# A change to a kernel

A Trainium2 kernel in Tile for eight cores. Each change is traced through the code before it is run; then its result is given, and at the end why.

## The inputs

From the reference program:

~~~python
kernel_name = 'mk_vit_tower_cls_d1_tok_img512_r4_3752cc'
~~~

The reference program's inputs, by name, type and shape, before any split over the cores:

~~~text
x: bfloat16 [64, 2, 104, 104]
cls_tok: bfloat16 [1, 1, 128]
L0_tok_gamma: bfloat16 [10, 104, 104]
L0_tok_beta: bfloat16 [10, 104, 104]
L0_tok_W: bfloat16 [128, 10, 8, 8]
L0_tok_b: bfloat16 [128]
L0_attn_Wq: bfloat16 [64, 128]
L0_attn_Wk: bfloat16 [64, 128]
L0_attn_Wv: bfloat16 [128, 128]
L0_attn_Wgk1: bfloat16 [16, 128]
L0_attn_Wgk2: bfloat16 [64, 16]
L0_attn_bgk2: bfloat16 [64]
L0_attn_gnorm_w: bfloat16 [32]
L0_attn_Wg: bfloat16 [128, 128]
L0_attn_Wo: bfloat16 [128, 128]
L0_ffn_router_w: bfloat16 [128, 8]
L0_ffn_w1: bfloat16 [8, 128, 512]
L0_ffn_b1: bfloat16 [8, 512]
L0_ffn_w2: bfloat16 [8, 512, 128]
L0_ffn_b2: bfloat16 [8, 128]
L0_ffn_gamma: bfloat16 [8, 128]
L0_ffn_beta: bfloat16 [8, 128]
~~~

## The kernel

This version passes the check below. Lines that stand in the diff are not repeated here, as marked.

~~~python
import concourse.bass as bass
from concourse import mybir
from contextlib import ExitStack
BF = mybir.dt.bfloat16
F32 = mybir.dt.float32
U32 = mybir.dt.uint32
AF = mybir.ActivationFunctionType
OP = mybir.AluOpType
# ... lines 9 to 16 stand in the diff
def input_shard_spec():
    return {"x": (ALLAX, None, None, None)}
def kernel(tc, ins, outs):
    nc = tc.nc
    out = outs[0]
    with ExitStack() as st:
        cpool = st.enter_context(tc.sbuf_pool(name="const", bufs=1))
        wpool = st.enter_context(tc.sbuf_pool(name="work", bufs=2))
        pp = st.enter_context(tc.psum_pool(name="pp", bufs=2))
        def ctile(shape, dt, name):
            return cpool.tile(shape, dt, name=name)
        def ts(o, i, s1, s2, o0, o1=OP.bypass):
            nc.vector.tensor_scalar(o, i, s1, s2, o0, o1)
        nc.scalar.preload_act_table_set("natural_log_exp_and_others")
        x = ins["x"]
# ... lines 32 to 48 stand in the diff
            for g, (dr, dw) in enumerate(shifts):
                p0 = 64 * bh + 8 * g
# ... lines 51 to 74 stand in the diff
        wk = ldw("wk", [64, 128], ins["L0_attn_Wk"][:, :])
        wv = ldw("wv", [128, 128], ins["L0_attn_Wv"][:, :])
        wg = ldw("wg", [128, 128], ins["L0_attn_Wg"][:, :])
        wo = ldw("wo", [128, 128], ins["L0_attn_Wo"][:, :])
# ... lines 79 to 107 stand in the diff
        oh = ctile([128, NB], F32, "oh")
        nc.gpsimd.memset(oh[:], 1.0)
        nc.gpsimd.affine_select(out=oh[:], in_=oh[:], pattern=[[-16, NB]], compare_op=OP.is_ge, fill=0.0, base=0, channel_multiplier=1)
        nc.gpsimd.affine_select(out=oh[:], in_=oh[:], pattern=[[16, NB]], compare_op=OP.is_ge, fill=0.0, base=15, channel_multiplier=-1)
        cen = ctile([128, 128], BF, "cen")
        nc.gpsimd.memset(cen[:], -1.0 / 128)
        nc.gpsimd.affine_select(out=cen[:], in_=cen[:], pattern=[[-1, 128]], compare_op=OP.not_equal, fill=127.0 / 128, base=0, channel_multiplier=1)
        mask = ctile([HC, 3, HC], BF, "mask")
        nc.gpsimd.memset(mask[:], 1.0)
        for blk in (0, 2):
            nc.gpsimd.affine_select(out=mask[:, blk], in_=mask[:, blk], pattern=[[1, HC]], compare_op=OP.is_ge, fill=0.0, base=0, channel_multiplier=-1)
        jm = ctile([128, 128], BF, "jm")
        nc.gpsimd.memset(jm[:], 1.0 / 128)
        j32 = ctile([128, 128], BF, "j32")
# ... lines 122 to 128 stand in the diff
        nc.gpsimd.memset(onesn[:], 1.0 / NPIX)
        voh = ctile([128, 72], BF, "voh")
        nc.gpsimd.memset(voh[:], 0.0)
        nc.gpsimd.memset(voh[:].rearrange("p (a b) -> p a b", b=9)[:, :, 0:1], 1.0 / 128)
        eps = {}
        for v in (1e-7, 1e-5, 1e-6):
            eps[v] = ctile([128, 1], F32, "eps%d" % len(eps))
            nc.vector.memset(eps[v][:], v)
        onec = ctile([128, 1], F32, "onec")
        nc.vector.memset(onec[:], 1.0)
        wre = wtok[:].rearrange("e (g c i j) -> e c j g i", g=5, c=2, j=8)
        for c in range(2):
            for o in (0, 64):
                dst = wc[:, :, c, o:o + 40].rearrange("e j (g i) -> e j g i", g=5)
                if c:
                    nc.vector.tensor_copy(dst, wre[:, c])
                else:
                    nc.scalar.copy(dst, wre[:, c])
        wT = ctile([104, 8, 2, 128], BF, "wT")
        for half in range(2):
            p = pp.tile([104, 8, 128], BF, name="pwt", tag="a%d" % half)
            for k in range(8):
                nc.tensor.transpose(p[:, k], wc[:, 4 * half + k // 2, k % 2], ident[:])
            dst = wT[:, 4 * half:4 * half + 4].rearrange("p j c e -> p (j c) e")
            if half:
                nc.vector.tensor_copy(dst, p[:])
            else:
                nc.scalar.copy(dst, p[:])
        gi = ctile([128, 3], U32, "gi")
        ts(gi[:, 0:1], pi[:], 3, 7, OP.logical_shift_right, OP.bitwise_and)
        ts(gi[:, 1:2], pi[:], 7, None, OP.bitwise_and)
        gf = ctile([128, 2], F32, "gf")
        nc.vector.tensor_copy(gf[:], gi[:, 0:2])
        pm = ctile([128, 8], F32, "pm")
        gc, ic = gf[:, 0:1], gf[:, 1:2]
        ts(pm[:, 4:5], gc, 1.0, None, OP.is_equal)
        nc.vector.scalar_tensor_tensor(pm[:, 0:1], gc, 3.0, pm[:, 4:5], OP.is_equal, OP.add)
        ts(pm[:, 5:6], gc, 2.0, None, OP.is_equal)
        nc.vector.scalar_tensor_tensor(pm[:, 1:2], gc, 4.0, pm[:, 5:6], OP.is_equal, OP.add)
        ts(pm[:, 6:7], ic, 4.0, None, OP.is_lt)
        nc.vector.scalar_tensor_tensor(pm[:, 2:3], gc, 3.0, pm[:, 6:7], OP.is_ge, OP.mult)
        nc.vector.tensor_tensor(pm[:, 4:5], pm[:, 4:5], pm[:, 5:6], OP.add)
        nc.vector.scalar_tensor_tensor(pm[:, 3:4], ic, 4.0, pm[:, 4:5], OP.is_ge, OP.mult)
        keep = ctile([128, 4], F32, "keep")
        ts(keep[:], pm[:, 0:4], -1.0, 1.0, OP.mult, OP.add)
        aw = ctile([128, 13], F32, "aw")
        nc.vector.memset(aw[:], 2.0)
        em = ctile([128, 2], F32, "em")
        ts(em[:, 0:1], ic, 0.0, None, OP.is_equal)
        ts(em[:, 1:2], ic, 7.0, None, OP.is_equal)
# ... lines 179 to 189 stand in the diff
        E = ctile([128, 2, 2, 13], F32, "E")
        for s, src in enumerate((xs, xq)):
            nc.vector.tensor_reduce(R[:, s], src[:], AX.X, OP.add)
            for q, o in enumerate((0, 100)):
                nc.vector.tensor_reduce(E[:, q, s], src[:, :, o:o + 4], AX.X, OP.add)
        nc.vector.tensor_tensor(E[:, 0], E[:, 0], E[:, 1], OP.add)
        nc.vector.scalar_tensor_tensor(E[:, 0], R[:], 2.0, E[:, 0], OP.mult, OP.subtract)
        nc.vector.tensor_tensor(E[:, 0], E[:, 0], aw[:].unsqueeze(1).broadcast_to([128, 2, 13]), OP.mult)
        nc.vector.tensor_tensor(R[:], R[:], E[:, 0], OP.add)
        V = ctile([128, 2], F32, "V")
        nc.vector.tensor_reduce(V[:], R[:], AX.X, OP.add)
        Vb = ctile([128, 2, NB], F32, "Vb")
        nc.vector.tensor_tensor(Vb[:], oh[:].unsqueeze(1).broadcast_to([128, 2, NB]), V[:].unsqueeze(2).broadcast_to([128, 2, NB]), OP.mult)
        pst = pp.tile([128, 2, NB], F32, name="pst", tag="a0")
        nc.tensor.matmul(pst[:].rearrange("p s b -> p (s b)"), lhsT=onesn[:], rhs=Vb[:].rearrange("p s b -> p (s b)"), start=True, stop=True)
        mom = ctile([128, 2, NB], F32, "mom")
        nc.vector.tensor_copy(mom[:], pst[:])
        tv = ctile([128, NB], F32, "tv")
        nc.vector.tensor_tensor(tv[:], mom[:, 0], mom[:, 0], OP.mult)
        nc.vector.tensor_tensor(tv[:], mom[:, 1], tv[:], OP.subtract)
        trs = ctile([128, NB], F32, "trs")
        nc.scalar.activation(trs[:], tv[:], AF.Ln, bias=eps[1e-7][:])
        nc.scalar.activation(trs[:], trs[:], AF.Exp, scale=-0.5)
        nmr = ctile([128, NB], F32, "nmr")
        nc.vector.scalar_tensor_tensor(nmr[:], mom[:, 0], -1.0, trs[:], OP.mult, OP.mult)
        zt = xt[:].rearrange("p (b r) w -> p b r w", b=4)
# ... lines 216 to 230 stand in the diff
        nc.vector.tensor_copy(tokbf[:], tokb[:])
        Bs = ctile([128, 169], F32, "Bs")
        nc.scalar.activation(Bs[:], pB[:].rearrange("p a b -> p (a b)"), AF.Identity, bias=tokbf[:])
        def tr(src, rows, tag):
            cols = src.free_size()
            p = pp.tile([128, 128], BF, name="trp", tag=tag, bufs=4 if tag == "m" else 2)
            nc.tensor.transpose(p[:cols, :rows], src, ident[:rows, :rows])
            return p[:cols, :rows]
        def padT(src, name, scale, tag):
            t = ctile([128, 4, 32], BF, name)
            nc.gpsimd.memset(t[:], 0.0)
            p = tr(src, 64, tag)
            ts(t[:, :, 0:16], p.rearrange("e (h k) -> e h k", h=4), scale, None, OP.mult)
            return t[:].rearrange("e h k -> e (h k)")
        wgk2T = ctile([16, 64], BF, "wgk2T")
        nc.vector.tensor_copy(wgk2T[:], tr(wgk2[:], 64, "a0"))
        wgkT = ctile([128, 4, 32], BF, "wgkT")
        nc.gpsimd.memset(wgkT[:], 0.0)
        p = pp.tile([128, 64], F32, name="pgk", tag="a0")
        nc.tensor.matmul(p[:], lhsT=wgk1[:], rhs=wgk2T[:], start=True, stop=True)
        nc.vector.tensor_copy(wgkT[:, :, 0:16], p[:].rearrange("e (h k) -> e h k", h=4))
        wgkTf = wgkT[:].rearrange("e h k -> e (h k)")
        bgkf = ctile([128, 1], F32, "bgkf")
        nc.vector.tensor_copy(bgkf[:], bgk[:])
        wqT = padT(wq[:], "wqT", 0.25, "m")
        wkT = padT(wk[:], "wkT", 1.0, "m")
        wvT = ctile([128, 128], BF, "wvT")
        nc.vector.tensor_copy(wvT[:], tr(wv[:], 128, "m"))
        wgT = ctile([128, 128], BF, "wgT")
        nc.vector.tensor_copy(wgT[:], tr(wg[:], 128, "m"))
        gnf = ctile([128, 1], F32, "gnf")
# ... lines 262 to 280 stand in the diff
            ts(bb[32:40], bb[32:40], bm[32:40], None, OP.subtract)
            bT = ctile([128, 40], F32, "bT")
            nc.vector.tensor_copy(bT[:], tr(bb[:], 40, "m"))
            gsel = ctile([8, 8, 128], BF, "gsel")
            nc.vector.tensor_tensor(gsel[:], fgb[:, 0].unsqueeze(1).broadcast_to([8, 8, 128]),
                                    ident[0:8, 0:8].unsqueeze(2).broadcast_to([8, 8, 128]), OP.mult)
# ... lines 287 to 473 stand in the diff
                    if f % 2:
                        yield
                if prev is not None:
                    second(e - 1, prev)
                    yield
# ... lines 479 to 543 stand in the diff
~~~

## The check

Each version is built for the chip and then run in the instruction-level simulator with its race detector on. The run must end, and the outputs must be finite and agree with the reference within bounds. A version can fail by a data race, a semaphore race, a deadlock, NaN or inf, wrong values, a read of memory that it has not written, or a refusal by the build. The simulator fills memory that was never written with NaN and refuses most reads of bytes that still belong to an earlier tile. Tile gives a tile its slot at its first write; tiles of one tag take their slots in the order in which the code first writes them, while other ready work may be reordered; a deadlock over slots is found when the kernel is built.

## Change 1, to the kernel above

~~~diff
--- before.py
+++ after.py
@@ -9,8 +9,9 @@
 AX = mybir.AxisListType
 NB = 8
 T = 170
-C2 = 2 * T
-NCH = 4
+CHUNKS = ((0, 1, 2), (4, 5, 6), (3, 7))
+NCH = len(CHUNKS)
+CM = 3 * T
 HC = 85
 NPIX = 10 * 104 * 104
 ALLAX = ("core_a", "core_b", "hbm")
@@ -32,17 +33,12 @@
         xt = ctile([104, 104, 104], BF, "xt")
         nc.vector.memset(xt[0:40, 0, :], 0.0)
         nc.vector.memset(xt[64:104, 103, :], 0.0)
-        dmae = [nc.sync, nc.scalar]
-        nd = [0]
-        def dma(o, i, **kw):
-            nd[0] += 1
-            dmae[nd[0] % 2].dma_start(out=o, in_=i, **kw)
         wtok = ctile([128, 640], BF, "wtok")
-        dma(wtok[:], ins["L0_tok_W"].rearrange("e c i j -> e (c i j)"))
-        gb = ctile([40, 2, 26, 104], BF, "gb")
-        def dma_gb(s_, nm):
-            for g in range(5):
-                dma(gb[8 * g:8 * g + 8, s_], ins[nm][2 * g:2 * g + 2].rearrange("c (q i) w -> i (c q) w", i=8))
+        nc.scalar.dma_start(out=wtok[:], in_=ins["L0_tok_W"].rearrange("e c i j -> e (c i j)"))
+        gam = wpool.tile([40, 26, 104], BF, name="gam", tag="A")
+        bet = wpool.tile([40, 26, 104], BF, name="bet", tag="A")
+        def dma_gb(eng, t, nm, g):
+            eng.dma_start(out=t[8 * g:8 * g + 8], in_=ins[nm][2 * g:2 * g + 2].rearrange("c (q i) w -> i (c q) w", i=8))
         xfl = x.rearrange("b c h w -> (b c h w)")
         shifts = [(0, 0), (4, -4), (4, 4), (-4, -4), (-4, 4)]
         def dma_x(bh):
@@ -51,24 +47,26 @@
                 qa = 1 if (dr < 0 and bh == 0) else 0
                 qb = 103 if (dr > 0 and bh == 1) else 104
                 base = (bh * 104 + qa) * 832 + dr * 104 + dw
-                dma(xt[p0:p0 + 8, qa:qb, :], xfl[base:base + (qb - qa) * 832].rearrange("(q i w) -> i q w", i=8, w=104))
+                nc.sync.dma_start(out=xt[p0:p0 + 8, qa:qb, :], in_=xfl[base:base + (qb - qa) * 832].rearrange("(q i w) -> i q w", i=8, w=104))
                 wd, ws = max(0, -dw), max(0, dw)
                 if qa:
-                    dma(xt[p0 + 4:p0 + 8, 0, wd:wd + 100], x[0, 0, 0:4, ws:ws + 100])
+                    nc.sync.dma_start(out=xt[p0 + 4:p0 + 8, 0, wd:wd + 100], in_=x[0, 0, 0:4, ws:ws + 100])
                 if qb == 103:
-                    dma(xt[p0:p0 + 4, 103, wd:wd + 100], x[NB - 1, 1, 100:104, ws:ws + 100])
-        dma_gb(0, "L0_tok_gamma")
-        xs = wpool.tile([128, 13, 104], BF, name="xs", tag="hid", bufs=4)
-        dma(xs[:], x.rearrange("b c (k r) w -> (b c k) r w", r=13))
+                    nc.sync.dma_start(out=xt[p0:p0 + 4, 103, wd:wd + 100], in_=x[NB - 1, 1, 100:104, ws:ws + 100])
+        for g in range(5):
+            dma_gb(nc.scalar if g % 2 else nc.sync, gam, "L0_tok_gamma", g)
+        xs = wpool.tile([128, 13, 104], BF, name="xs", tag="hid", bufs=2)
+        nc.scalar.dma_start(out=xs[:], in_=x.rearrange("b c (k r) w -> (b c k) r w", r=13))
         dma_x(0)
-        dma_gb(1, "L0_tok_beta")
+        for g in range(5):
+            dma_gb(nc.sync, bet, "L0_tok_beta", g)
         dma_x(1)
-        def ldw(name, shape, src):
+        def ldw(name, shape, src, eng=nc.gpsimd):
             t = ctile(shape, BF, name)
-            nc.gpsimd.dma_start(out=t[:], in_=src)
+            eng.dma_start(out=t[:], in_=src)
             return t
+        tokb = ldw("tokb", [128, 1], ins["L0_tok_b"].rearrange("(e a) -> e a", a=1))
         cls = ldw("cls", [128, 1], ins["cls_tok"].rearrange("a b e -> e (a b)"))
-        tokb = ldw("tokb", [128, 1], ins["L0_tok_b"].rearrange("(e a) -> e a", a=1))
         wgk1 = ldw("wgk1", [16, 128], ins["L0_attn_Wgk1"][:, :])
         wgk2 = ldw("wgk2", [64, 16], ins["L0_attn_Wgk2"][:, :])
         wq = ldw("wq", [64, 128], ins["L0_attn_Wq"][:, :])
@@ -79,29 +77,30 @@
         bgk = ctile([128, 1], BF, "bgk")
         nc.vector.memset(bgk[:], 0.0)
         gnw = ctile([128, 1], BF, "gnw")
-        rw = ctile([128, 8], BF, "rw")
         for h in range(4):
-            nc.scalar.dma_start(out=bgk[32 * h:32 * h + 16, :], in_=ins["L0_attn_bgk2"][16 * h:16 * h + 16].rearrange("(e a) -> e a", a=1))
+            nc.sync.dma_start(out=bgk[32 * h:32 * h + 16, :], in_=ins["L0_attn_bgk2"][16 * h:16 * h + 16].rearrange("(e a) -> e a", a=1))
             nc.sync.dma_start(out=gnw[32 * h:32 * h + 32, :], in_=ins["L0_attn_gnorm_w"].rearrange("(e a) -> e a", a=1))
-        nc.scalar.dma_start(out=rw[:], in_=ins["L0_ffn_router_w"][:, :])
-        bb = ctile([40, 128], BF, "bb")
-        nc.scalar.dma_start(out=bb[0:32], in_=ins["L0_ffn_b1"].rearrange("e (k f) -> (e k) f", f=128))
-        nc.scalar.dma_start(out=bb[32:40], in_=ins["L0_ffn_b2"][:, :])
-        fgb = ctile([8, 2, 128], BF, "fgb")
-        nc.sync.dma_start(out=fgb[:, 0], in_=ins["L0_ffn_gamma"][:, :])
-        nc.sync.dma_start(out=fgb[:, 1], in_=ins["L0_ffn_beta"][:, :])
         w2 = ctile([128, 32, 128], BF, "w2")
-        w2d = ins["L0_ffn_w2"].rearrange("e (k f) d -> f (e k) d", f=128)
-        for i in range(2):
-            nc.sync.dma_start(out=w2[:, 16 * i:16 * i + 16], in_=w2d[:, 16 * i:16 * i + 16])
         w1 = ctile([128, 8, 512], BF, "w1")
-        w1d = ins["L0_ffn_w1"].rearrange("e d f -> d e f")
-        for i in range(2):
-            nc.scalar.dma_start(out=w1[:, 4 * i:4 * i + 4], in_=w1d[:, 4 * i:4 * i + 4])
+        def late_loads():
+            t = {}
+            t["rw"] = ldw("rw", [128, 8], ins["L0_ffn_router_w"][:, :], nc.sync)
+            t["bb"] = bb = ctile([40, 128], BF, "bb")
+            nc.sync.dma_start(out=bb[0:32], in_=ins["L0_ffn_b1"].rearrange("e (k f) -> (e k) f", f=128))
+            nc.sync.dma_start(out=bb[32:40], in_=ins["L0_ffn_b2"][:, :])
+            t["fgb"] = fgb = ctile([8, 2, 128], BF, "fgb")
+            nc.sync.dma_start(out=fgb[:, 0], in_=ins["L0_ffn_gamma"][:, :])
+            nc.sync.dma_start(out=fgb[:, 1], in_=ins["L0_ffn_beta"][:, :])
+            w2d = ins["L0_ffn_w2"].rearrange("e (k f) d -> f (e k) d", f=128)
+            w1d = ins["L0_ffn_w1"].rearrange("e d f -> d e f")
+            for i in range(2):
+                nc.sync.dma_start(out=w2[:, 16 * i:16 * i + 16], in_=w2d[:, 16 * i:16 * i + 16])
+                nc.sync.dma_start(out=w1[:, 4 * i:4 * i + 4], in_=w1d[:, 4 * i:4 * i + 4])
+            return t
         ident = ctile([128, 128], BF, "ident")
         nc.gpsimd.memset(ident[:], 0.0)
         nc.gpsimd.affine_select(out=ident[:], in_=ident[:], pattern=[[-1, 128]], compare_op=OP.not_equal, fill=1.0, base=0, channel_multiplier=1)
-        wc = wpool.tile([128, 8, 2, 104], BF, name="wc", tag="A")
+        wc = wpool.tile([128, 8, 2, 104], BF, name="wc", tag="hid", bufs=2)
         nc.gpsimd.memset(wc[:, :, :, 40:64], 0.0)
         pi = ctile([128, 1], U32, "pi")
         nc.gpsimd.iota(pi[:], pattern=[[0, 1]], base=0, channel_multiplier=1)
@@ -122,7 +121,7 @@
         nc.gpsimd.memset(j32[:], 0.0)
         for h in range(4):
             nc.gpsimd.memset(j32[32 * h:32 * h + 32, 32 * h:32 * h + 32], 1.0 / 32)
-        rst = ctile([128, C2], BF, "rst")
+        rst = ctile([128, CM], BF, "rst")
         nc.gpsimd.memset(rst[:], 1.0)
         nc.gpsimd.memset(rst[:].rearrange("p (c t) -> p c t", t=HC)[:, :, 0:1], 0.0)
         onesn = ctile([128, 128], F32, "onesn")
@@ -179,11 +178,13 @@
         ts(aw[:, 0:4], aw[:, 0:4], em[:, 0:1], None, OP.subtract)
         ts(aw[:, 9:13], aw[:, 9:13], em[:, 1:2], None, OP.subtract)
         gmk = ctile([104, 26, 104], BF, "gmk")
-        nc.vector.tensor_copy(gmk[0:40], gb[:, 0])
+        nc.vector.tensor_copy(gmk[0:40], gam[:])
         gmv = gmk[:].rearrange("p (c q) w -> p c q w", c=2)
         for k_, sl in ((0, gmk[0:40, :, 0:4]), (1, gmk[0:40, :, 100:104]), (2, gmv[0:40, :, 0, :]), (3, gmv[0:40, :, 12, :])):
             ts(sl, sl, keep[0:40, k_:k_ + 1], None, OP.mult)
         nc.sync.dma_start(out=gmk[64:104], in_=gmk[0:40])
+        late = late_loads()
+        rw, bb, fgb = late["rw"], late["bb"], late["fgb"]
         xq = wpool.tile([128, 13, 104], F32, name="xq", tag="z")
         nc.scalar.activation(xq[:], xs[:], AF.Square)
         R = ctile([128, 2, 13], F32, "R")
@@ -216,15 +217,15 @@
         def zmul(eng, bh, bl):
             sl = slice(64 * bh, 64 * bh + 40)
             eng.tensor_tensor(zt[sl, bl], zt[sl, bl], gmk[sl], OP.mult)
-        for bl in range(2):
-            zmul(nc.vector, 0, bl)
+        for bl in range(3):
+            zmul(nc.gpsimd if bl == 2 else nc.vector, 0, bl)
         pG = pp.tile([128, 13, 13], F32, name="pG", tag="a1")
         pB = pp.tile([128, 13, 13], F32, name="pB", tag="a1")
-        gbv = gb[:].rearrange("p s (c q) (x j) -> p s c q x j", c=2, j=8)
-        for s_, p_ in enumerate((pG, pB)):
+        for p_, t_ in ((pG, gam), (pB, bet)):
+            gbv = t_[:].rearrange("p (c q) (x j) -> p c q x j", c=2, j=8)
             for j in range(8):
                 for c in range(2):
-                    nc.tensor.matmul(p_[:], lhsT=wT[0:40, j, c, :], rhs=gbv[:, s_, c, :, :, j], start=(j + c == 0), stop=(j + c == 8))
+                    nc.tensor.matmul(p_[:], lhsT=wT[0:40, j, c, :], rhs=gbv[:, c, :, :, j], start=(j + c == 0), stop=(j + c == 8))
         Gs = ctile([128, 169], F32, "Gs")
         nc.scalar.copy(Gs[:], pG[:].rearrange("p a b -> p (a b)"))
         tokbf = ctile([128, 1], F32, "tokbf")
@@ -262,19 +263,21 @@
         nc.vector.tensor_copy(gnf[:], gnw[:])
         woT = ctile([128, 128], BF, "woT")
         ts(woT[:], tr(wo[:], 128, "m"), gnf[:], None, OP.mult)
-        mine = ctile([HC, NCH, 4, 128], BF, "mine")
-        every = ctile([HC, NCH, 8, 512], BF, "every")
+        mine = [ctile([HC, 2 * len(im), 128], BF, "mine%d" % i) for i, im in enumerate(CHUNKS)]
+        every = [ctile([HC, 8, 256 * len(im)], BF, "every%d" % i) for i, im in enumerate(CHUNKS)]
         ffn = {}
         def ffn_weights():
             w2m = ctile([128, 32], F32, "w2m")
-            nc.vector.tensor_reduce(w2m[:], w2[:], AX.X, OP.add)
             w2mb = ctile([128, 32], BF, "w2mb")
-            ts(w2mb[:], w2m[:], 1.0 / 128, None, OP.mult)
             w2c = w2[:].rearrange("p (e k) d -> p e k d", e=8)
-            w2cv = w2[:]
             for i in range(4):
                 s8 = slice(8 * i, 8 * i + 8)
-                nc.gpsimd.tensor_tensor(w2cv[:, s8], w2[:, s8], w2mb[:, s8].unsqueeze(2).broadcast_to([128, 8, 128]), OP.subtract)
+                hs = wpool.tile([128, 8, 64], BF, name="hs", tag="v")
+                nc.vector.tensor_tensor(hs[:], w2[:, s8, 0:64], w2[:, s8, 64:128], OP.add)
+                nc.vector.tensor_tensor(hs[:, :, 0:32], hs[:, :, 0:32], hs[:, :, 32:64], OP.add)
+                nc.vector.tensor_reduce(w2m[:, s8], hs[:, :, 0:32], AX.X, OP.add)
+                ts(w2mb[:, s8], w2m[:, s8], 1.0 / 128, None, OP.mult)
+                nc.gpsimd.tensor_tensor(w2[:, s8], w2[:, s8], w2mb[:, s8].unsqueeze(2).broadcast_to([128, 8, 128]), OP.subtract)
             bm = ctile([40, 1], F32, "bm")
             nc.vector.tensor_reduce(bm[32:40], bb[32:40], AX.X, OP.add)
             ts(bm[32:40], bm[32:40], 1.0 / 128, None, OP.mult)
@@ -287,187 +290,202 @@
             ffn.update(w2c=w2c, bT=bT, gsel=gsel)
         zv = zt.rearrange("p b (c q) (x j) -> p b c q x j", c=2, j=8)
         coll = []
-        def attn(ch, res):
-            bh, bl = ch % 2, 2 * (ch // 2)
-            b0 = 4 * bh + bl
-            tg = "a%d" % (ch % 2)
+        def conv(ch, res, tg):
+            imgs = CHUNKS[ch]
+            pz = pp.tile([128, len(imgs), 169], F32, name="pz", tag=tg)
+            res["pz"] = pz
+            for q, b in enumerate(imgs):
+                bh, bl = b // 4, b % 4
+                for j in range(8):
+                    for c in range(2):
+                        nc.tensor.matmul(pz[:, q], lhsT=wT[64 * bh:64 * bh + 40, j, c, :],
+                                         rhs=zv[64 * bh:64 * bh + 40, bl, c, :, :, j], start=(j + c == 0), stop=(j + c == 8),
+                                         skip_group_check=True)
+                    yield
+        def attn(ch, res, tg):
+            imgs = CHUNKS[ch]
+            ni = len(imgs)
+            n, nh = ni * T, 2 * ni
             def work(shape, dt, name, bufs=2):
                 return wpool.tile(shape, dt, name=name, tag=name, bufs=bufs)
             def ptile(shape, name):
                 return pp.tile(shape, F32, name=name, tag=tg)
-            def layernorm(src_bf, epsv, dst, tagp):
-                pc = ptile([128, C2], "pc")
+            def layernorm(src_bf, epsv, dst):
+                pc = ptile([128, n], "pc")
                 nc.tensor.matmul(pc[:], lhsT=cen[:], rhs=src_bf, start=True, stop=True)
-                sq = work([128, C2], BF, "sq")
+                sq = work([128, n], BF, "sq")
                 nc.scalar.activation(sq[:], pc[:], AF.Square)
                 yield
-                pvv = ptile([128, C2], "pvv")
+                pvv = ptile([128, n], "pvv")
                 nc.tensor.matmul(pvv[:], lhsT=jm[:], rhs=sq[:], start=True, stop=True)
-                r = work([128, C2], F32, "r")
+                r = work([128, n], F32, "r")
                 nc.scalar.activation(r[:], pvv[:], AF.Ln, bias=eps[epsv][:])
                 nc.scalar.activation(r[:], r[:], AF.Exp, scale=-0.5)
                 nc.vector.tensor_tensor(dst, pc[:], r[:], OP.mult)
                 yield
-            pz = ptile([128, 2, 169], "pz")
-            for q in range(2):
-                for j in range(8):
-                    for c in range(2):
-                        nc.tensor.matmul(pz[:, q], lhsT=wT[64 * bh:64 * bh + 40, j, c, :],
-                                         rhs=zv[64 * bh:64 * bh + 40, bl + q, c, :, :, j], start=(j + c == 0), stop=(j + c == 8),
-                                         skip_group_check=True)
-                yield
-            h = work([128, 2, T], BF, "h")
-            nc.gpsimd.tensor_copy(h[:, :, 0:1], cls[:].unsqueeze(1).broadcast_to([128, 2, 1]))
-            for q in range(2):
-                b = b0 + q
+            pz = res["pz"]
+            h = work([128, ni, T], BF, "h")
+            nc.gpsimd.tensor_copy(h[:, :, 0:1], cls[:].unsqueeze(1).broadcast_to([128, ni, 1]))
+            for q, b in enumerate(imgs):
                 t1 = work([128, 169], F32, "t1")
                 nc.vector.scalar_tensor_tensor(t1[:], Gs[:], nmr[:, b:b + 1], Bs[:], OP.mult, OP.add)
                 nc.vector.scalar_tensor_tensor(h[:, q, 1:T], pz[:, q], trs[:, b:b + 1], t1[:], OP.mult, OP.add)
             hf = h[:].rearrange("p a t -> p (a t)")
             yield
-            hn = work([128, C2], BF, "hn")
-            yield from layernorm(hf, 1e-5, hn[:], "1")
-            pk = ptile([128, C2], "pk")
+            hn = work([128, n], BF, "hn")
+            yield from layernorm(hf, 1e-5, hn[:])
+            pk = ptile([128, n], "pk")
             nc.tensor.matmul(pk[:], lhsT=wgkTf, rhs=hn[:], start=True, stop=True)
-            a = work([128, C2], F32, "ga")
+            a = work([128, n], F32, "ga")
             nc.scalar.activation(a[:], pk[:], AF.Abs, bias=bgkf[:])
             nc.scalar.activation(a[:], a[:], AF.Exp, scale=-1.0)
             nc.scalar.activation(a[:], a[:], AF.Ln, bias=onec[:])
-            m = work([128, C2], F32, "gm")
+            m = work([128, n], F32, "gm")
             ts(m[:], pk[:], bgkf[:], 0.0, OP.add, OP.min)
             yield
-            pv4 = ptile([HC, 4, 128], "pv4")
-            for c in range(4):
-                nc.tensor.matmul(pv4[:, c], lhsT=hn[:, c * HC:(c + 1) * HC], rhs=wvT[:], start=True, stop=True)
-            v = work([HC, 2, 2, 128], BF, "v")
-            nc.scalar.copy(v[:].rearrange("p b c d -> p (b c) d"), pv4[:])
-            yield
+            pg = ptile([128, n], "pg")
+            nc.tensor.matmul(pg[:], lhsT=wgT[:], rhs=hn[:], start=True, stop=True)
+            sg = work([128, n], F32, "sg")
+            nc.scalar.activation(sg[:], pg[:], AF.Exp, scale=-1.0)
+            nc.gpsimd.tensor_scalar(sg[:], sg[:], 1e18, None, OP.min)
             nc.vector.tensor_tensor(m[:], m[:], a[:], OP.subtract)
-            L = work([128, 4, HC], F32, "L")
-            nc.vector.tensor_tensor_scan(L[:].rearrange("p c t -> p (c t)"), rst[:], m[:], 0.0, OP.mult, OP.add)
+            L = work([128, nh, HC], F32, "L", 1)
+            nc.vector.tensor_tensor_scan(L[:].rearrange("p c t -> p (c t)"), rst[:, 0:n], m[:], 0.0, OP.mult, OP.add)
+            yield
             D = m[:].rearrange("p (c t) -> p c t", t=HC)
-            nc.vector.tensor_tensor(D, L[:], L[:, :, 42:43].broadcast_to([128, 4, HC]), OP.subtract)
+            nc.vector.tensor_tensor(D, L[:], L[:, :, 42:43].broadcast_to([128, nh, HC]), OP.subtract)
             Df = m[:]
-            yield
-            fx = work([128, 2, 1], F32, "fx")
+            nc.scalar.activation(sg[:], sg[:], AF.Ln, bias=onec[:])
+            fx = work([128, ni, 1], F32, "fx")
             Lr = L[:].rearrange("p (b c) t -> p b c t", c=2)
             Dr = D.rearrange("p (b c) t -> p b c t", c=2)
             nc.vector.tensor_tensor(fx[:], Dr[:, :, 0, HC - 1:HC], Lr[:, :, 1, 42:43], OP.add)
+            yield
             eq = a
             nc.scalar.activation(eq[:], Df, AF.Exp, scale=1.0 / 16)
-            ek = work([128, C2], F32, "r")
+            ek = work([128, n], F32, "r")
             nc.scalar.activation(ek[:], Df, AF.Exp, scale=-1.0 / 16)
             nc.scalar.activation(fx[:], fx[:], AF.Exp, scale=1.0 / 16)
-            pq = ptile([128, C2], "pq")
+            nc.scalar.activation(sg[:], sg[:], AF.Exp, scale=-1.0)
+            gs = work([128, n], BF, "gs")
+            nc.vector.tensor_tensor(gs[:], pg[:], sg[:], OP.mult)
+            yield
+            pq = ptile([128, n], "pq")
             nc.tensor.matmul(pq[:], lhsT=wqT, rhs=hn[:], start=True, stop=True)
-            qi = work([128, 2, 2, HC], BF, "qi")
+            qi = work([128, ni, 2, HC], BF, "qi")
             nc.vector.tensor_tensor(qi[:].rearrange("p b c t -> p (b c t)"), pq[:], eq[:], OP.mult)
-            yield
-            pkk = ptile([128, C2], "pkk")
+            pkk = ptile([128, n], "pkk")
             nc.tensor.matmul(pkk[:], lhsT=wkT, rhs=hn[:], start=True, stop=True)
-            ki = work([128, 2, 2, HC], BF, "ki")
+            ki = work([128, ni, 2, HC], BF, "ki")
             nc.vector.tensor_tensor(ki[:].rearrange("p b c t -> p (b c t)"), pkk[:], ek[:], OP.mult)
-            kc = work([128, 2, HC], BF, "kc")
-            nc.gpsimd.tensor_tensor(kc[:], ki[:, :, 0], fx[:].broadcast_to([128, 2, HC]), OP.mult)
-            yield
-            A = work([HC, 4, 2, 3, HC], BF, "A")
+            kc = work([128, ni, HC], BF, "kc")
+            nc.gpsimd.tensor_tensor(kc[:], ki[:, :, 0], fx[:].broadcast_to([128, ni, HC]), OP.mult)
+            yield
+            v = work([HC, ni, 2, 128], BF, "v")
+            vf = v[:].rearrange("p b c d -> p (b c) d")
+            for c0 in range(0, nh, 4):
+                cn = min(4, nh - c0)
+                pv4 = ptile([HC, cn, 128], "pv4")
+                for c in range(cn):
+                    nc.tensor.matmul(pv4[:, c], lhsT=hn[:, (c0 + c) * HC:(c0 + c + 1) * HC], rhs=wvT[:], start=True, stop=True)
+                nc.scalar.copy(vf[:, c0:c0 + cn], pv4[:])
+                yield
+            A = work([HC, 4 * ni, 3, HC], BF, "A")
+            for p0 in range(0, 4 * ni, 2):
+                psc = ptile([HC, 2, 3, HC], "psc")
+                for i in range(2):
+                    hd, q = (p0 + i) // ni, (p0 + i) % ni
+                    sl = slice(32 * hd, 32 * hd + 32)
+                    for blk, (kt, qt) in enumerate(((ki[sl, q, 0], qi[sl, q, 0]), (kc[sl, q], qi[sl, q, 1]), (ki[sl, q, 1], qi[sl, q, 1]))):
+                        nc.tensor.matmul(psc[:, i, blk], lhsT=kt, rhs=qt, start=True, stop=True)
+                if (p0 // 2) % 3 == 0:
+                    nc.vector.tensor_tensor(A[:, p0:p0 + 2], psc[:], mask[:].unsqueeze(1).broadcast_to([HC, 2, 3, HC]), OP.mult)
+                else:
+                    nc.scalar.copy(A[:, p0:p0 + 2], psc[:])
+                    for blk in (0, 2):
+                        av = A[:, p0:p0 + 2, blk]
+                        nc.gpsimd.affine_select(out=av, in_=av, pattern=[[0, 2], [1, HC]], compare_op=OP.is_ge, fill=0.0, base=0, channel_multiplier=-1)
+                yield
+            po = ptile([128, ni, 2, HC], "po")
             for hd in range(4):
                 sl = slice(32 * hd, 32 * hd + 32)
-                psc = ptile([HC, 2, 3, HC], "psc")
-                for q in range(2):
-                    for blk, (kt, qt) in enumerate(((ki[sl, q, 0], qi[sl, q, 0]), (kc[sl, q], qi[sl, q, 1]), (ki[sl, q, 1], qi[sl, q, 1]))):
-                        nc.tensor.matmul(psc[:, q, blk], lhsT=kt, rhs=qt, start=True, stop=True)
-                nc.vector.tensor_tensor(A[:, hd], psc[:], mask[:].unsqueeze(1).broadcast_to([HC, 2, 3, HC]), OP.mult)
-                yield
-            po = ptile([128, 2, 2, HC], "po")
-            for hd in range(4):
-                sl = slice(32 * hd, 32 * hd + 32)
-                for q in range(2):
-                    nc.tensor.matmul(po[sl, q, 0], lhsT=v[:, q, 0, sl], rhs=A[:, hd, q, 0], start=True, stop=True, tile_position=(0, 32 * hd))
-                    nc.tensor.matmul(po[sl, q, 1], lhsT=v[:, q, 0, sl], rhs=A[:, hd, q, 1], start=True, stop=False, tile_position=(0, 32 * hd))
-                    nc.tensor.matmul(po[sl, q, 1], lhsT=v[:, q, 1, sl], rhs=A[:, hd, q, 2], start=False, stop=True, tile_position=(0, 32 * hd))
+                for q in range(ni):
+                    Aq = A[:, hd * ni + q]
+                    nc.tensor.matmul(po[sl, q, 0], lhsT=v[:, q, 0, sl], rhs=Aq[:, 0], start=True, stop=True, tile_position=(0, 32 * hd))
+                    nc.tensor.matmul(po[sl, q, 1], lhsT=v[:, q, 0, sl], rhs=Aq[:, 1], start=True, stop=False, tile_position=(0, 32 * hd))
+                    nc.tensor.matmul(po[sl, q, 1], lhsT=v[:, q, 1, sl], rhs=Aq[:, 2], start=False, stop=True, tile_position=(0, 32 * hd))
             pof = po[:].rearrange("p b c t -> p (b c t)")
-            osq = work([128, C2], BF, "osq")
+            osq = work([128, n], BF, "sq")
             nc.scalar.activation(osq[:], pof, AF.Square)
-            ocp = work([128, C2], BF, "ocp")
-            nc.vector.tensor_copy(ocp[:], pof)
-            yield
-            pms = ptile([128, C2], "pms")
+            yield
+            pms = ptile([128, n], "pms")
             nc.tensor.matmul(pms[:], lhsT=j32[:], rhs=osq[:], start=True, stop=True)
-            lm = work([128, C2], F32, "lm")
+            lm = work([128, n], F32, "r")
             nc.scalar.activation(lm[:], pms[:], AF.Ln, bias=eps[1e-5][:])
-            pg = ptile([128, C2], "pg")
-            nc.tensor.matmul(pg[:], lhsT=wgT[:], rhs=hn[:], start=True, stop=True)
-            ga2 = work([128, C2], F32, "ga2")
-            nc.scalar.activation(ga2[:], pg[:], AF.Abs)
-            nc.scalar.activation(ga2[:], ga2[:], AF.Exp, scale=-1.0)
-            nc.scalar.activation(ga2[:], ga2[:], AF.Ln, bias=onec[:])
-            sg = work([128, C2], F32, "sg")
-            nc.vector.scalar_tensor_tensor(sg[:], pg[:], 0.0, ga2[:], OP.min, OP.subtract)
-            og = work([128, C2], BF, "og")
-            nc.vector.tensor_tensor(og[:], pg[:], ocp[:], OP.mult)
-            yield
-            nc.vector.scalar_tensor_tensor(sg[:], lm[:], -0.5, sg[:], OP.mult, OP.add)
-            fe = osq
-            nc.scalar.activation(fe[:], sg[:], AF.Exp)
-            nc.vector.tensor_tensor(og[:], og[:], fe[:], OP.mult)
-            yield
-            pa = ptile([128, C2], "pa")
+            rm = work([128, n], BF, "rm")
+            nc.scalar.activation(rm[:], lm[:], AF.Exp, scale=-0.5)
+            nc.vector.tensor_tensor(gs[:], gs[:], rm[:], OP.mult)
+            og = rm
+            nc.vector.tensor_tensor(og[:], pof, gs[:], OP.mult)
+            yield
+            pa = ptile([128, n], "pa")
             nc.tensor.matmul(pa[:], lhsT=woT[:], rhs=og[:], start=True, stop=False)
             nc.tensor.matmul(pa[:], lhsT=ident[:], rhs=hf, start=False, stop=True)
-            h2 = work([128, C2], BF, "h2", 3)
+            h2 = work([128, n], BF, "h2")
             nc.scalar.copy(h2[:], pa[:])
             yield
-            xf = work([128, C2], BF, "xf", 3)
-            yield from layernorm(h2[:], 1e-6, xf[:], "2")
-            pl = ptile([HC, 4, 8], "pl")
-            for c in range(4):
+            xf = work([128, n], BF, "xf")
+            yield from layernorm(h2[:], 1e-6, xf[:])
+            pl = ptile([HC, nh, 8], "pl")
+            for c in range(nh):
                 nc.tensor.matmul(pl[:, c], lhsT=xf[:, c * HC:(c + 1) * HC], rhs=rw[:], start=True, stop=True)
-            lg = work([HC, 4, 8], F32, "lg")
+            lg = work([HC, nh, 8], F32, "lg")
             nc.vector.tensor_copy(lg[:], pl[:])
-            mx = work([HC, 4, 8], F32, "mx")
-            for c in range(4):
+            mx = work([HC, nh, 8], F32, "mx")
+            for c in range(nh):
                 nc.vector.max(mx[:, c], lg[:, c])
-            ex = work([HC, 4, 8], F32, "ex")
-            nc.vector.tensor_tensor(ex[:], lg[:], mx[:, :, 0:1].broadcast_to([HC, 4, 8]), OP.subtract)
+            ex = work([HC, nh, 8], F32, "ex")
+            nc.vector.tensor_tensor(ex[:], lg[:], mx[:, :, 0:1].broadcast_to([HC, nh, 8]), OP.subtract)
             nc.scalar.activation(ex[:], ex[:], AF.Exp)
-            nc.vector.tensor_tensor(lg[:], lg[:], mx[:, :, 1:2].broadcast_to([HC, 4, 8]), OP.is_ge)
+            nc.vector.tensor_tensor(lg[:], lg[:], mx[:, :, 1:2].broadcast_to([HC, nh, 8]), OP.is_ge)
             nc.vector.tensor_tensor(ex[:], ex[:], lg[:], OP.mult)
-            yield
-            dn = work([HC, 4], F32, "dn")
+            dn = work([HC, nh], F32, "dn")
             nc.vector.tensor_reduce(dn[:], ex[:], AX.X, OP.add)
             nc.vector.reciprocal(dn[:], dn[:])
-            wv8 = work([HC, 4, 8], BF, "wv8")
-            nc.vector.tensor_tensor(wv8[:], ex[:], dn[:].unsqueeze(2).broadcast_to([HC, 4, 8]), OP.mult)
-            pt = pp.tile([8, 4, 86], BF, name="pt", tag=tg)
-            for c in range(4):
+            wv8 = work([HC, nh, 8], BF, "wv8")
+            nc.vector.tensor_tensor(wv8[:], ex[:], dn[:].unsqueeze(2).broadcast_to([HC, nh, 8]), OP.mult)
+            pt = pp.tile([8, nh, 86], BF, name="pt", tag=tg)
+            for c in range(nh):
                 nc.tensor.transpose(pt[:, c, 0:HC], wv8[:, c], ident[:HC, :HC])
-            wTok = work([8, C2], BF, "wTok", 3)
-            nc.vector.tensor_copy(wTok[:].rearrange("p (c t) -> p c t", c=4), pt[:, :, 0:HC])
+            wTok = work([8, n], BF, "wTok")
+            nc.vector.tensor_copy(wTok[:].rearrange("p (c t) -> p c t", c=nh), pt[:, :, 0:HC])
             res.update(h2=h2, xf=xf, wTok=wTok)
             yield
-        def moe(ch, res):
-            h2, xf, wTok = res["h2"], res["xf"], res["wTok"]
-            w2c, bT, gsel = ffn["w2c"], ffn["bT"], ffn["gsel"]
-            bh, bl = ch % 2, 2 * (ch // 2)
-            def ptile(shape, name, dt=F32):
-                return pp.tile(shape, dt, name=name, tag="m", bufs=4)
-            z = wpool.tile([128, 8, C2], BF, name="z", tag="z")
-            sq = wpool.tile([128, 8, C2], BF, name="sq8")
+        def moe_a(ch, res):
+            n = len(CHUNKS[ch]) * T
+            xf = res["xf"]
+            if not ffn:
+                ffn_weights()
+            w2c, bT = ffn["w2c"], ffn["bT"]
+            def ptile(name):
+                return pp.tile([128, n], F32, name=name, tag="m", bufs=4)
+            z = wpool.tile([128, 8, n], BF, name="z", tag="z")
+            res["z"], res["sq"] = z, []
             def second(e, hid):
-                p2 = ptile([128, C2], "p2")
+                p2 = ptile("p2")
                 for f in range(4):
-                    nc.tensor.matmul(p2[:], lhsT=w2c[:, e, f], rhs=hid[:, f], start=(f == 0), stop=False)
-                nc.tensor.matmul(p2[:], lhsT=ident[:], rhs=xf[:], start=False, stop=True)
-                nc.scalar.activation(z[:, e], p2[:], AF.Identity, bias=bT[:, 32 + e:33 + e])
-                nc.vector.tensor_tensor(sq[:, e], z[:, e], z[:, e], OP.mult)
+                    nc.tensor.matmul(p2[:], lhsT=w2c[:, e, f], rhs=hid[:, f], start=(f == 0), stop=(f == 3))
+                nc.vector.scalar_tensor_tensor(z[:, e], p2[:], bT[:, 32 + e:33 + e], xf[:], OP.add, OP.add)
+                sq = wpool.tile([128, n], BF, name="sqe", tag="sqe", bufs=10)
+                nc.gpsimd.tensor_tensor(sq[:], z[:, e], z[:, e], OP.mult)
+                res["sq"].append(sq)
             prev = None
             for e in range(8):
-                hid = wpool.tile([128, 4, C2], BF, name="hid", tag="hid", bufs=4)
+                hid = wpool.tile([128, 4, n], BF, name="hid", tag="hid", bufs=2)
                 for f in range(4):
-                    p1 = ptile([128, C2], "p1")
+                    p1 = ptile("p1")
                     nc.tensor.matmul(p1[:], lhsT=w1[:, e, f * 128:(f + 1) * 128], rhs=xf[:], start=True, stop=True)
-                    if f % 2:
+                    if f != 1 or e % 4 == 3:
                         nc.scalar.activation(hid[:, f], p1[:], AF.Relu, bias=bT[:, 4 * e + f:4 * e + f + 1])
                     else:
                         ts(hid[:, f], p1[:], bT[:, 4 * e + f:4 * e + f + 1], 0.0, OP.add, OP.max)
@@ -479,65 +497,90 @@
                 prev = hid
             second(7, prev)
             yield
-            pvr = ptile([8, C2], "pvr")
+        def moe_b(ch, res):
+            imgs = CHUNKS[ch]
+            ni = len(imgs)
+            n = ni * T
+            last = ch == NCH - 1
+            h2, wTok, z = res["h2"], res["wTok"], res["z"]
+            gsel = ffn["gsel"]
+            def ptile(shape, name, dt=F32):
+                return pp.tile(shape, dt, name=name, tag="a1")
+            pvr = ptile([8, n], "pvr")
             for e in range(8):
-                nc.tensor.matmul(pvr[:], lhsT=voh[:, 8 * e:8 * e + 8], rhs=sq[:, e], start=(e == 0), stop=(e == 7))
-            r8 = wpool.tile([8, C2], F32, name="r8")
+                nc.tensor.matmul(pvr[:], lhsT=voh[:, 8 * e:8 * e + 8], rhs=res["sq"][e][:], start=(e == 0), stop=(e == 7))
+            r8 = wpool.tile([8, n], F32, name="r8", tag="r8", bufs=1)
             nc.scalar.activation(r8[:], pvr[:], AF.Ln, bias=eps[1e-6][0:8])
             nc.scalar.activation(r8[:], r8[:], AF.Exp, scale=-0.5)
-            wr = wpool.tile([8, C2], BF, name="wr")
+            wr = wpool.tile([8, n], BF, name="wr", tag="wr", bufs=1)
             nc.vector.tensor_tensor(wr[:], r8[:], wTok[:], OP.mult)
             yield
+            acc = wpool.tile([128, n], F32, name="acc", tag="acc", bufs=1)
             for e in range(8):
-                pb = ptile([128, C2], "pb")
+                pb = ptile([128, n], "pb")
                 nc.tensor.matmul(pb[:], lhsT=gsel[:, e], rhs=wr[:], start=True, stop=True)
                 nc.vector.tensor_tensor(z[:, e], pb[:], z[:, e], OP.mult)
-                if e % 2:
-                    yield
-            pac = ptile([128, C2], "pac")
+                if e and not last:
+                    nc.gpsimd.tensor_tensor(acc[:], z[:, 0] if e == 1 else acc[:], z[:, e], OP.add)
+                yield
+            pac = ptile([128, n], "pac")
             nc.tensor.matmul(pac[:], lhsT=ident[:], rhs=h2[:], start=True, stop=False)
-            nc.tensor.matmul(pac[:], lhsT=fgb[:, 1], rhs=wTok[:], start=False, stop=False)
-            for e in range(8):
-                nc.tensor.matmul(pac[:], lhsT=ident[:], rhs=z[:, e], start=False, stop=(e == 7))
-            ab = wpool.tile([128, C2], BF, name="ab")
-            nc.scalar.copy(ab[:], pac[:])
-            yield
-            av = ab[:].rearrange("p (b t two) -> p b two t", b=2, two=2)
-            pt = ptile([HC, 4, 128], "ptt", BF)
-            for q in range(2):
+            nc.tensor.matmul(pac[:], lhsT=fgb[:, 1], rhs=wTok[:], start=False, stop=not last)
+            ab = wpool.tile([128, n], BF, name="ab", tag="sq")
+            if last:
+                for e in range(8):
+                    nc.tensor.matmul(pac[:], lhsT=ident[:], rhs=z[:, e], start=False, stop=(e == 7))
+                nc.scalar.copy(ab[:], pac[:])
+            else:
+                nc.vector.tensor_tensor(ab[:], pac[:], acc[:], OP.add)
+            yield
+            av = ab[:].rearrange("p (b t two) -> p b two t", b=ni, two=2)
+            pt = ptile([HC, 2 * ni, 128], "ptt", BF)
+            for q in range(ni):
                 for par in range(2):
                     nc.tensor.transpose(pt[:, 2 * q + par], av[:, q, par], ident[:])
-            nc.scalar.copy(mine[:, ch], pt[:])
+            nc.scalar.copy(mine[ch][:], pt[:])
             if not coll:
-                coll.append(st.enter_context(tc.collective(replica_groups=[list(range(8))], shared_outs=[every[:]], sems=NCH)))
+                coll.append(st.enter_context(tc.collective(replica_groups=[list(range(8))], shared_outs=[e_[:] for e_ in every], sems=NCH)))
             cc = coll[0]
-            cc.remote_dma_broadcast_einops(every[:, ch], mine[:, ch].rearrange("p a d -> p (a d)"), remote_sem=cc.sems[ch], repeat="R p f -> S p R f")
-            cc.wait_inc(cc.sems[ch], 16, acquire=[every[:, ch]])
-            b0 = 4 * bh + bl
+            cc.remote_dma_broadcast_einops(every[ch][:], mine[ch][:].rearrange("p a d -> p (a d)"), remote_sem=cc.sems[ch], repeat="R p f -> S p R f")
+            cc.wait_inc(cc.sems[ch], 16, acquire=[every[ch][:]])
             ov = out.rearrange("(r b) (p a) d -> p r b (a d)", b=NB, a=2)
-            ev = every[:, ch].rearrange("p r (q f) -> p r q f", q=2)
-            for q in range(2):
-                dmae[q].dma_start(out=ov[:, :, b0 + q], in_=ev[:, :, q])
-            yield
-        def chunk(ch):
-            if ch:
-                bh, bl = ch % 2, 2 * (ch // 2)
-                for q in range(2):
-                    zmul(nc.vector if ch == 1 else nc.gpsimd, bh, bl + q)
-            res = {}
-            yield from attn(ch, res)
-            if not ffn:
-                ffn_weights()
-            yield from moe(ch, res)
-        STAG = 12
-        live, nxt, tick = [], 0, 0
-        while nxt < NCH or live:
-            if nxt < NCH and tick >= nxt * STAG:
-                live.append(chunk(nxt))
-                nxt += 1
-            for g_ in list(live):
+            ev = every[ch][:].rearrange("p r (q f) -> p r q f", q=ni)
+            for q, b in enumerate(imgs):
+                (nc.sync, nc.scalar)[q % 2].dma_start(out=ov[:, :, b], in_=ev[:, :, q])
+            yield
+        res = [{} for _ in CHUNKS]
+        def zmuls(ch):
+            for i, b in enumerate(CHUNKS[ch]):
+                zmul(nc.gpsimd if (i == 2 or ch == 2) else nc.vector, b // 4, b % 4)
+            return
+            yield
+        plan = {
+            "c0": (conv(0, res[0], "a0"), (), 0),
+            "z1": (zmuls(1), (), 0),
+            "c1": (conv(1, res[1], "a1"), ("z1",), 0),
+            "t0": (attn(0, res[0], "a0"), ("c0",), 0),
+            "z2": (zmuls(2), ("c1",), 0),
+            "t1": (attn(1, res[1], "a1"), ("c1",), 4),
+            "A0": (moe_a(0, res[0]), ("t0",), 0),
+            "c2": (conv(2, res[2], "a0"), ("t0", "z2"), 0),
+            "t2": (attn(2, res[2], "a0"), ("c2",), 0),
+            "B0": (moe_b(0, res[0]), ("A0", "t1"), 0),
+            "A1": (moe_a(1, res[1]), ("A0", "t1"), 0),
+            "B1": (moe_b(1, res[1]), ("A1", "B0"), 0),
+            "A2": (moe_a(2, res[2]), ("A1", "t2"), 0),
+            "B2": (moe_b(2, res[2]), ("A2", "B1"), 0),
+        }
+        done, hold = set(), {k: v[2] for k, v in plan.items()}
+        while len(done) < len(plan):
+            for k, (g_, need, _) in plan.items():
+                if k in done or not all(d in done for d in need):
+                    continue
+                if hold[k]:
+                    hold[k] -= 1
+                    continue
                 try:
                     next(g_)
                 except StopIteration:
-                    live.remove(g_)
-            tick += 1
+                    done.add(k)
~~~

### Trace

1. Hunks in order.
   - Constants: `CHUNKS = ((0, 1, 2), (4, 5, 6), (3, 7))`, three chunks, `CM = 510`.
   - Loads: `gb` is split into `gam` and `bet` (tag "A"). `xs` and `wc` move to tag "hid" with bufs=2. DMA queues are fixed.
   - `late_loads()` issues the router, bias, w1 and w2 loads after `gmk`.
   - `rst` is widened. `zmul` covers three images up front. `pG`/`pB` read `gam`/`bet`.
   - `mine` and `every` become lists. `ffn_weights` computes means through `hs` (tag "v").
   - `conv` is split from `attn`, n is 510 or 340, and the sigmoid form changes. The `psc` tiles hold pairs of a flattened (head, image) index.
   - `moe` is split into `moe_a` (tag "m") and `moe_b` (tag "a1"), with `sqe` bufs=10 and `acc`.
   - A dependency plan replaces the staggered driver.

2. Do the wider PSUM tiles fit a bank? `pz` is 3·169·4 = 2028 B, and the n=510 tiles are 2040 B. `pv4` is 4·128·4 = 2048 B, so six columns run as 4 then 2. `psc` is 2·3·85·4 = 2040 B and `ptt` is 6·128·2 = 1536 B. All stay within 2048 B. Tags a0, a1 and m take 2+2+4 = 8 banks.

3. Is SBUF space enough? Large constants are `xt` 21632, `every` 3·4096+3·4096+2·4096 = 32768, w1 and w2 16384, `gmk` 5408, `wT` 4096 and `mine` 4096. With the small ones this is about 97 KB. Work tiles: A 2·6120, z 2·8160, hid 2·4080, sqe 10·1020, and the remaining n-wide tiles about 50 KB, so about 97 KB. The total of roughly 195 KB is below about 212,800 B, by more than 5 KiB.

4. Who writes the moved names? `rw`, `bb` and `fgb` are bound from `late` before any generator runs. `w1` and `w2` are written by both halves of the `late_loads` loop before `ffn_weights` is called in `moe_a`. `gam` and `bet` are filled for g = 0..4, 40 partitions. `zmul` covers 0,1,2 before the plan, 4,5,6 in z1 and 3,7 in z2. c1 needs z1 and c2 needs z2, so each image is scaled once before its convolution.

5. Can "hid" with two slots lock? `hid` e is filled, then `second(e - 1, prev)` reads e-1, so at e=0, e=4 and e=7 at most two are live. `xs` and `wc` have their last readers before the plan. Tag "A" releases `gam` and `bet` after `pG`, `pB` and the `gmk` copy. These close.

6. Can `h2` lock? By tick count, t2 writes the third `h2` before B0 reads the first in `pac`. The third copy waits for `pac`. B0 needs a1, sqe, r8, wr and acc, none held by t2. Its `ab` shares tag "sq" and follows t2's second-layernorm `sq` in order. That `sq` waits on `h2`, which `pac` releases without needing `ab`. The chain ends. `wTok` behaves alike. For `sqe`, B0 reads its eight at its first trip, alongside A1's start, so ten slots serve.

7. Are the values kept? `sg` becomes exp(-ln(1+exp(-g))), the sigmoid, with exp(-g) capped at 1e18. `gs` times `rm` times `po` matches the old product. `acc` sums z[0..7] in fp32: at e=1 it takes z0 and z1, and at e=7 the last. Chunk 2 sums through the PE instead. `affine_select` on blocks 0 and 2 builds the same triangle as `mask`. Pool touches only SBUF here.

8. Which row tiles write one `psc`? The new loop has `hd, q = (p0 + i) // ni, (p0 + i) % ni` and `sl = slice(32 * hd, 32 * hd + 32)`. With ni = 3:
   - p0=0 gives (0,0) and (0,1), both row tile 0.
   - p0=2 gives (0,2) and then (1,0): operands at partitions 0..31, then 32..63.
   - p0=8 gives (2,2) and then (3,0): rows 64 and 96.
   - p0=10 stays in head 3.

   At p0=2 the same 2 KiB bank, output partitions 0..84, receives `psc[:, 0, blk]` from row tile 0 and `psc[:, 1, blk]` from row tile 32. The old loop made one `psc` per head, hence one row tile per bank.

9. Does anything order those two writes? Between `nc.tensor.matmul(psc[:, i, blk], ...)` for i=0 and i=1 stands no read and no other engine, only PE queue order. The Trainium skill's tensor-engine page states that matmuls on different row groups run concurrently, starting about 4 ns apart. Its PSUM page states that two TensorE writes from different row tiles of one tiling mode into one bank × quadrant raise PSUM_COLLISION, and that software must synchronise them. Tile gives two TensorE instructions of one tile queue order only, which is not enough across row tiles. Disjoint columns do not help, since the conflict is per bank and quadrant. The suspicion stands.

10. Does `conv` meet the same? Chunk 2 has imgs (3, 7): b=3 gives bh=0, lhsT at partitions 0..39, and b=7 gives bh=1, lhsT at 64..103. Both write `pz`, one bank, columns 0..168 and 169..337, all 128 partitions. The last matmul for image 3 and the first for image 7 come from different row tiles with only a `yield` between, which is no instruction. Chunks 0 and 1 each keep one bh, as the old chunks did. This is a second instance.

11. Is `po` a third? Its operands start at partition 0 with K=85. Only the column position changes, and different column tiles write different quadrants. It closes.

12. Is the collective ordered? `cc.wait_inc(cc.sems[ch], 16, acquire=[every[ch][:]])` uses one semaphore per chunk, three in all, and B0, B1, B2 are chained in the plan. It closes.

13. Weighing: space, slots, values and first writes close. What remains is the pair of row-tile mixes in one bank, reached first in chunk 0's `psc` at p0=2 and again in chunk 2's `pz`. The `psc` pair has no semaphore or reader between its writes. The forecast is a PSUM bank conflict reported as a race. The doubt is whether the detector models concurrency between row tiles; if it does not, the version would pass.

Verdict before the run: it fails with a data race (chance of passing: 40 in 100).

### Result

The version failed with a data race.

~~~text
concourse.bass_interp.WorkerRaceCondition: Worker process crashed during simulation: 1 (exit code 1), 2 (exit code 1), 3 (exit code 1), 4 (exit code 1), 5 (exit code 1), 6 (exit code 1), 7 (exit code 1), 8 (exit code 1)
Worker 1 raised bass_rust.PsumBankConflict: PSUM bank conflict (core 0): PE WRITE(psc_626) and the earlier PE WRITE(psc_626) both use PSUM bank 0, partitions 0-31, and nothing orders them: the earlier instruction is PE instruction #347 and engine PE is only synchronized with PE instructions through #327. PSUM collision: two Tensor Engine matmuls from different row tiles (stationary operands at SBUF partitions 0 and 32, tiling mode 32x128) write the same PSUM bank quadrant (partitions 0-84 and 0-84) without ordering. The PE array runs different row tiles of one tiling mode concurrently; on trn2 [cut]
Prior Instruction I-629 :  PE Matmult out=[dt.float32@psc_626_set+170:[[510, 85], [1, 85]]] in=[dt.bfloat16@qi_571_set+425:[[510, 32], [1, 85]], dt.bfloat16@ki_575_set+425:[[510, 32], [1, 85]]] start_tensor_calc=True stop_tensor_calc=True tile_size=(32, 128) tile_position=(0, 0) ldweights=False  layer=timed_kernel
Current Instruction I-630 :  PE Matmult out=[dt.float32@psc_626_set+255:[[510, 85], [1, 85]]] in=[dt.bfloat16@qi_571_set+16320:[[510, 32], [1, 85]], dt.bfloat16@ki_575_set+16320:[[510, 32], [1, 85]]] start_tensor_calc=True stop_tensor_calc=True tile_size=(32, 128) tile_position=(32, 0) ldweights=False  layer=timed_kernel
Prior Instruction Traceback:
File "kernel.py", line 584, in kernel
next(g_)
File "kernel.py", line 400, in attn
nc.tensor.matmul(psc[:, i, blk], lhsT=kt, rhs=qt, start=True, stop=True)
~~~

## Trying a fix

Steps 8 and 9 found this fault: I-629 (row tile 0) and I-630 (row tile 32) are the two writes that `p0=2` puts in `psc_626`, bank 0. Each `psc` must keep to one head. Step 10's `pz` gets one tile per image half.

~~~diff
--- before.py
+++ after.py
@@ -293,8 +293,12 @@
         def conv(ch, res, tg):
             imgs = CHUNKS[ch]
-            pz = pp.tile([128, len(imgs), 169], F32, name="pz", tag=tg)
-            res["pz"] = pz
+            halves = {}
+            res["pz"] = []
             for q, b in enumerate(imgs):
                 bh, bl = b // 4, b % 4
+                if bh not in halves:
+                    halves[bh] = pp.tile([128, len(imgs), 169], F32, name="pz", tag=tg)
+                pz = halves[bh]
+                res["pz"].append(pz[:, q])
                 for j in range(8):
                     for c in range(2):
@@ -330,5 +334,5 @@
                 t1 = work([128, 169], F32, "t1")
                 nc.vector.scalar_tensor_tensor(t1[:], Gs[:], nmr[:, b:b + 1], Bs[:], OP.mult, OP.add)
-                nc.vector.scalar_tensor_tensor(h[:, q, 1:T], pz[:, q], trs[:, b:b + 1], t1[:], OP.mult, OP.add)
+                nc.vector.scalar_tensor_tensor(h[:, q, 1:T], pz[q], trs[:, b:b + 1], t1[:], OP.mult, OP.add)
             hf = h[:].rearrange("p a t -> p (a t)")
             yield
@@ -392,7 +396,7 @@
                 yield
             A = work([HC, 4 * ni, 3, HC], BF, "A")
-            for p0 in range(0, 4 * ni, 2):
-                psc = ptile([HC, 2, 3, HC], "psc")
-                for i in range(2):
+            for p0, pn in [(hd * ni + q0, min(2, ni - q0)) for hd in range(4) for q0 in range(0, ni, 2)]:
+                psc = ptile([HC, pn, 3, HC], "psc")
+                for i in range(pn):
                     hd, q = (p0 + i) // ni, (p0 + i) % ni
                     sl = slice(32 * hd, 32 * hd + 32)
@@ -400,10 +404,10 @@
                         nc.tensor.matmul(psc[:, i, blk], lhsT=kt, rhs=qt, start=True, stop=True)
                 if (p0 // 2) % 3 == 0:
-                    nc.vector.tensor_tensor(A[:, p0:p0 + 2], psc[:], mask[:].unsqueeze(1).broadcast_to([HC, 2, 3, HC]), OP.mult)
+                    nc.vector.tensor_tensor(A[:, p0:p0 + pn], psc[:], mask[:].unsqueeze(1).broadcast_to([HC, pn, 3, HC]), OP.mult)
                 else:
-                    nc.scalar.copy(A[:, p0:p0 + 2], psc[:])
+                    nc.scalar.copy(A[:, p0:p0 + pn], psc[:])
                     for blk in (0, 2):
-                        av = A[:, p0:p0 + 2, blk]
-                        nc.gpsimd.affine_select(out=av, in_=av, pattern=[[0, 2], [1, HC]], compare_op=OP.is_ge, fill=0.0, base=0, channel_multiplier=-1)
+                        av = A[:, p0:p0 + pn, blk]
+                        nc.gpsimd.affine_select(out=av, in_=av, pattern=[[0, pn], [1, HC]], compare_op=OP.is_ge, fill=0.0, base=0, channel_multiplier=-1)
                 yield
             po = ptile([128, ni, 2, HC], "po")
~~~

Each `psc` and each `pz` now sees one row tile, and a reused bank waits for its reader. Three-image chunks take eight `psc` tiles instead of six, so `t0` and `t1` each gain two trips and later work shifts alike. Chunk 2 holds both `a0` slots with `pz`; the writes to `h` free them before `pc`. SBUF is unchanged. The risk is a fault elsewhere that the first stop hid. Chance of passing: 76 in 100.

The patched version passed the check.

The run confirms that with one head per `psc` and one image half per `pz` the check passes; the patched version was not run on a chip. The patch cures the fault and gives up only the pairing across heads and the single `pz` tile of chunk 2. "the two writes that `p0=2` puts" is too few: that tile takes six, and these are the third and fourth. The `pz` hunk was not tested alone, so the run does not prove it was needed.

## Why change 1 failed

The rule is on the Trainium skill's PSUM page: different row tiles may not write one PSUM bank × quadrant at the same time, and software must order them. Tile's queue order does not. Before the change, each `psc` held one head and each `pz` one image half. A chip would be harmed: the page measured error 1004 at four or more fp32 columns per matmul, and these write 85.

The trace in hindsight. The forecast was right. Steps 8 and 9 decided it.

Every pair that step 8 lists is right: at `p0` = 8, index 8 gives (2,2) and index 9 gives (3,0), a second mix of row tiles. The unlisted `p0` = 4 and `p0` = 6 stay in heads 1 and 2.

Step 1 is wrong that `xs` moves to tag "hid": it had that tag before, and only its `bufs` falls from 4 to 2; `wc` is the tile that moves. Step 3's total is an estimate, with the small tiles not itemised. Step 6 rested on estimated ticks. The result settles the closing doubt: the detector does model row-tile concurrency. Step 10 is wrong that only a `yield` stands between the matmuls of image 3 and those of image 7: inside `conv` that is so, but at that `yield` the driver resumes `A0`, whose matmuls the code issues in between. Whether the detector would still report the two `pz` writes is not shown, since the failing run stopped before them; the patched version takes the mix of row tiles out of `pz` in any case.

To carry over. When a loop that fills one PSUM tile is re-indexed or regrouped, list the start partition of the stationary operand for every matmul into that tile; two different row tiles of one tiling mode in one bank × quadrant need separate banks, or a wait or an explicit drain between them.
